# A change to a kernel

A Trainium2 kernel in raw Bass. Each change is traced through the code before it is run; then its result is given, and at the end why.

## The inputs

The reference program's inputs, by name, type and shape:

~~~text
x: float32 [4, 128, 64, 64]
L0_conv_Wq: float32 [128, 128]
L0_conv_bq: float32 [128]
L0_conv_Wk: float32 [128, 128]
L0_conv_bk: float32 [128]
L1_conv_w1: float32 [16, 128]
L1_conv_in_gamma: float32 [16]
L1_conv_in_beta: float32 [16]
L1_conv_w2: float32 [1152, 16]
L1_conv_b2: float32 [1152]
L2_conv_dw_w: float32 [128, 1, 7, 7]
L2_conv_dw_b: float32 [128]
L2_conv_ln_g: float32 [128]
L2_conv_ln_b: float32 [128]
L2_conv_w1: float32 [512, 128]
L2_conv_b1: float32 [512]
L2_conv_w2: float32 [128, 512]
L2_conv_b2: float32 [128]
L2_conv_ls: float32 [128]
L3_conv_offset_w: float32 [27, 128, 3, 3]
L3_conv_offset_b: float32 [27]
L3_conv_weight: float32 [128, 128, 3, 3]
L3_conv_bias: float32 [128]
L3_conv_gamma: float32 [128]
L3_conv_beta: float32 [128]
L3_conv_run_mean: float32 [128]
L3_conv_run_var: float32 [128]
~~~

## The kernel

This version passes the check below. Parts that the changes do not touch are left out, as marked.

~~~python
from contextlib import ExitStack
import concourse.bass as bass
from concourse import mybir
F32 = mybir.dt.float32
BF16 = mybir.dt.bfloat16
I32 = mybir.dt.int32
U32 = mybir.dt.uint32
ALU = mybir.AluOpType
ACT = mybir.ActivationFunctionType
AX = mybir.AxisListType
N, C, H, W = 4, 128, 64, 64
L = H * W
CH = 512
NCH = L // CH
ROWS = CH // W
T = L // 128
TB = CH // 128
PAD = 3
HP = H + 2 * PAD
# ... lines 20 to 27 left out
NOFF = 27
TW = W + 2
# ... lines 30 to 46 left out
def build(nc, x, wq, wk, l1w1, l1w2, l1gb, l2w1, l2w2, offw, offb, dcnw, vecs, out):
    ctx = ExitStack()
    with ctx:
# ... lines 50 to 63 left out
        fold = sb("fold", [128, NOFF])
# ... lines 65 to 67 left out
        offb_s = sb("offb_s", [NOFF, 1])
        dcnw_s = sb("dcnw_s", [C, K1, C])
        vec = sb("vec", [C, NVEC])
        ident = sb("ident", [128, 128])
# ... lines 72 to 83 left out
        xn = sb("xn", [C, HP, HP])
        regk = sb("regk", [C, L])
        regq = sb("regq", [C, L])
# ... lines 87 to 98 left out
        xst = sb("xst", [C, 2, CH])
# ... lines 100 to 128 left out
        om = regq[:, 0:T * NOFF].rearrange("p (t o) -> p t o", o=NOFF)
        wrk = [regq[:, T * NOFF + a * WKN:T * NOFF + (a + 1) * WKN].rearrange("p (t k) -> p t k", k=K1)
               for a in range(11)]
        t_sb = regq
        z_all = regq
        offw_s = regq[:, 0:K1 * NOFF].rearrange("p (k o) -> p k o", o=NOFF)
        om54 = val[:].rearrange("p a k c -> p (a k c)")[:, 0:2 * CH].rearrange("p (u n) -> p u n", u=2)
        xt = valt[:].rearrange("p k n -> p (k n)")[:, 0:T * C]
# ... lines 137 to 150 left out
        P = [psum[:, b, :] for b in range(8)]
        TAIL, TAIL_TR, TAIL_CV = (N - 1) * T, P[0:3], P[4:6]
        O, ST, MX, TR, AUX = P[0:2], P[2:4], P[4:6], P[6:8], P[7]
        ST_FIRST = (P[2], P[3], P[6])
        def rows(c):
            return shifted(c, 0, 0)
        def shifted(c, dy, dx, image=None):
            image = xn if image is None else image
            if isinstance(c, int):
                r0 = PAD + ROWS * c + dy
                return image[:, r0:r0 + ROWS, PAD + dx:PAD + dx + W]
            return image[:, bass.ds(c * ROWS + (PAD + dy), ROWS), PAD + dx:PAD + dx + W]
# ... lines 163 to 165 left out
        def cols(t, c, w=CH):
            if isinstance(c, int):
                return t[:, c * w:(c + 1) * w]
            return t[:, bass.ds(c * w, w)]
        def patches(j, k):
            slot = j % TB
            if slot < 2:
                return G[:, slot, k, :]
            if k == K1 - 1:
                return xlf[:, (slot - 2) * PATCH:(slot - 1) * PATCH]
            return (regq, x_cur)[slot - 2][:, k * PATCH:(k + 1) * PATCH]
        def gathered(j):
            return s[f"gat{j % TB}"]
        def landed(m, j):
            return 16 * K1 * (T // TB * m + j // TB + 1)
        def begin(j):
            return 15 * j // 2
        def gather_at(j, k):
            return begin(j) - 12 + 5 * k // 6
        def tile_at(step, offset):
            for j in range(T):
                if begin(j) + offset == step:
                    return j
            return None
        def not_first(n):
            return not (isinstance(n, int) and n == 0)
        def as_rows(ap):
            return ap.rearrange("p (r w) -> p r w", w=W)
        def wait_alone(eng, semaphore, value):
            if not isinstance(value, int):
                value = eng.to_reg(value)
                eng.wait_ge(semaphore, 1)
            eng.wait_ge(semaphore, value)
        s = {name: sem(name) for name in (
            "w_in pool_setup dve_setup pe_setup b2_rows b2_in bn_ve bn_pow zeroed "
            "x_in gn_stats gn_grp gn_dev gn_ve gn_pow gn_ready gn_xn "
            "k_ps k_rdy kh_rdy kl_rdy vt_ps vt_rdy c0_rdy ql_rdy xh_zero xh_rdy xl_rdy offw_rdy "
            "q_ps q_rdy mx_ps mx_red mh_rdy sh_ps m_rdy si_ps si_rdy sh_add "
# ... lines 204 to 210 stand in the diff
        weights5 = [pair for at in range(0, 5 * RED, RED)
                    for pair in ((l1w1_s[:, at:at + RED], l1w1), (w2st[at:at + RED], l1w2),
                                 (l1gb_s[at:at + RED, :], l1gb))]
        WEIGHTS = len(weights) + len(weights5)
        block = ctx.enter_context(nc.Block())
        @block.sync
        def _(sp):
            sp.sem_inc(s["fin_out"], 16)
            sp.dma_start(x_cur[:], x[0]).then_inc(s["x_in"], 16)
            for dst, src in weights:
                sp.dma_start(dst, src).then_inc(s["w_in"], 16)
            wait_alone(sp, s["pool_setup"], 1)
            for dst, src in weights5:
                sp.dma_start(dst, src).then_inc(s["w_in"], 16)
            tab = table.rearrange("(y x) e -> y x e", x=TW)
            edge = (0, TW - 2, TW - 1)
            for q, part in enumerate([tab[a] for a in edge] + [tab[:, a, :] for a in edge]):
                sp.dma_start(part, slots[0:TW, 0, :]).then_inc(s["zeroed"], 16)
                sp.wait_ge(s["zeroed"], 16 * (q + 1))
            def residual_rows(n, i):
                src = x[n] if isinstance(n, int) else x[bass.ds(n, 1)].rearrange("o c l -> (o c) l")
                src = src.rearrange("(i t a) (q c) -> i (a q) t c", t=TB, a=TB, c=C)[i]
                sp.dma_start(xres.rearrange("p (t c) -> p t c", c=C), src).then_inc(s["xres_in"], 16)
            def attention_store(n, i):
                sp.wait_ge(s["ob_done"], NCH * n + i + 1)
                dst = attn_out.rearrange("(i t p) c -> i p t c", t=TB, p=128)[i]
                sp.dma_start(dst, ob[:].rearrange("p (t c) -> p t c", c=C)).then_inc(s["r_out"], 16)
            def attention_load(n, first, stop):
                sp.dma_start(x_cur[first:stop, :], attn_out.rearrange("(a b) c -> a (b c)", a=C)[first:stop])\
                    .then_inc(s["r_in"], 16)
            def dcn_load(g):
                sp.dma_start(xr[:], cols(x3_store, g)).then_inc(s["xr_in"], 16)
            def dcn_store(m, g):
                Gb = m * NCH + g
                sp.wait_ge(s["fin"], Gb + 1)
                dst = out[m] if isinstance(m, int) else out[bass.ds(m, 1)].rearrange("a c l -> (a c) l")
                sp.dma_start(cols(dst, g), fo[:]).then_inc(s["fin_out"], 16)
                if g + 1 < NCH:
                    dcn_load(g + 1)
            def sample(n, dcn, more):
                if dcn:
                    dcn_load(0)
                    wait_alone(sp, s["idx_rdy"], n)
                residual_rows(n, 0)
                for i in range(NCH):
# ... lines 256 to 260 left out
                    if i == NCH - 1:
                        wait_alone(sp, s["gn_xn"], 4 * (4 * n + 1))
# ... lines 263 to 272 left out
                wait_alone(sp, s["xa"], NCH * (n + 1) + 2)
                sp.wait_ge(s["fin"], NCH * n)
                sp.dma_start(x3_store, x_cur[:]).then_inc(s["x3_out"], 16)
                wait_alone(sp, s["x3_out"], 16 * (n + 1))
                if more:
                    next_x(n + 1)
                wait_alone(sp, s["val_rdy"], T * n + 2)
                tb = table.rearrange("(a h x) e -> h x a e", h=2, x=TW)
                for half in range(2):
                    wait_alone(sp, s["xt_ev"], NCH * n + (half + 1) * NCH // 2 + 2)
                    for cy in range(2):
                        for cx in range(2):
                            for h in range(2):
                                y0 = h + 1 - cy
                                a0 = y0 // 2 + half * T // 2
                                dst = tb[y0 % 2, 1 - cx:1 - cx + W, a0:a0 + T // 2,
                                         (2 * cy + cx) * C:(2 * cy + cx + 1) * C]
                                src = xt.rearrange("p (t c) -> p t c", c=C)[h * W:(h + 1) * W,
                                                                            half * T // 2:(half + 1) * T // 2]
                                sp.dma_start(dst, src).then_inc(s["tbl_w"], 16)
            def next_x(n):
                wait_alone(sp, s["xh_rdy"], 8 * n)
                sp.dma_start(x_cur[:], x[n] if isinstance(n, int)
                             else x[bass.ds(n, 1)].rearrange("a c l -> (a c) l")).then_inc(s["x_in"], 16)
            sample(0, False, True)
            for n in range(1, N - 1):
                sample(n, True, True)
            sample(N - 1, True, False)
            dcn_load(0)
            for i in range(NCH):
                dcn_store(N - 1, i)
            wait_alone(sp, s["tbl_w"], 256 * N)
            wait_alone(sp, s["fin_out"], 16 * NCH * N + 16)
        @block.tensor
# ... lines 307 to 313 stand in the diff
            for f in range(FT):
                last = mm(P[0][:, f:f + 1], l2w1_s[:, f * 128:(f + 1) * 128], vec[:, LNB:LNB + 1],
                          start=True, stop=True)
            last.then_inc(s["pe_setup"], 1)
            nc.tensor.transpose(P[1][0:K1, 0:C], vec[:, L1B:L1B + K1], ident[:]).then_inc(s["pe_setup"], 1)
            pe.wait_ge(s["dve_setup"], 1)
            def group_norm(gi):
                pe.wait_ge(s["gn_stats"], gi + 1)
                mm(O[0][:, 0:1], gavg[:], gst[:, 0:1], start=True, stop=True).then_inc(s["gn_grp"], 1)
                pe.wait_ge(s["gn_dev"], gi + 1)
                mm(O[1][:, 0:1], gavg[:], gst[:, 3:4], start=True, stop=True).then_inc(s["gn_grp"], 1)
            def q_project(n, i):
                if i == 1:
                    pe.wait_ge(s["ql_rdy"], NCH * n + 1)
                elif i > 1:
                    pe.wait_ge(s["xs_done"], NCH * n + i - 1)
                mm(AUX, wq_s[:], rows(i), start=True, stop=True).then_inc(s["q_ps"], 1)
            def key_chunk(n, c):
                wait_alone(pe, s["gn_xn"], 16 * n + c // 2 + 1)
                if c >= 2:
                    pe.wait_ge(s["k_rdy"], NCH * n + c - 1)
                mm(ST[c % 2], wk_s[:], rows(c), start=True, stop=True).then_inc(s["k_ps"], 1)
            def value_transposes(n, c):
                pe.wait_ge(s["kl_rdy"], NCH * n + c + 1)
                if c >= 2:
                    pe.wait_ge(s["vt_rdy"], NCH * n + c - 1)
                dst = O[c % 2].bitcast(BF16)
                for part, keys in enumerate((kh, kl)):
                    for t in range(TB):
                        at, tile = (TB * part + t) * 128, slice((TB * c + t) * 128, (TB * c + t + 1) * 128)
                        last = nc.tensor.transpose(dst[:, at:at + 128], keys[:, tile], identb[:])
                last.then_inc(s["vt_ps"], 1)
            def first_maxima(n, mc):
                pe.wait_ge(s["kh_rdy"], NCH * n + mc + 1)
# ... lines 348 to 354 left out
            def max_scores(n, at):
# ... lines 356 to 361 left out
                mm(MX[at % 2], qh[:, q0:q0 + 128], kh[:, mc * CH:(mc + 1) * CH], start=True, stop=True)\
# ... lines 363 to 376 left out
            def input_rows(n, i):
# ... lines 378 to 382 left out
                for t in range(TB):
                    last = nc.tensor.transpose(AUX[:, t * 128:(t + 1) * 128], xst[:, 0, t * 128:(t + 1) * 128],
                                               ident[:])
                last.then_inc(s["xft_ps"], 1)
            def scores(n, at):
# ... lines 388 to 396 left out
                mm(bank, kh[:, tile], cols(qh, i % Q_RING), start=True, stop=False)
                mm(bank, kh[:, tile], cols(ql, i % Q_RING), start=False, stop=False)
                mm(bank, kl[:, tile], cols(qh, i % Q_RING), start=False, stop=False)
                mm(bank, ones2[:], m2[:, i % 2, :], start=False, stop=True).then_inc(s["st_rdy"], 1)
            def first_scores(at):
# ... lines 402 to 410 left out
                mm(bank, kh[:, tile], cols(qh, i % Q_RING), start=True, stop=False)
                mm(bank, kh[:, tile], cols(ql, i % Q_RING), start=False, stop=False)
                mm(bank, kl[:, tile], cols(qh, i % Q_RING), start=False, stop=True).then_inc(s["st_rdy"], 1)
# ... lines 414 to 431 left out
            def dcn_transposes(m, j, r):
# ... lines 433 to 439 left out
                for k in range(3):
                    last = nc.tensor.transpose(TR[0][:, k * 128:(k + 1) * 128], val[:, j % 2, 3 * r + k, :],
                                               ident[:])
                last.then_inc(s["tr_ps"], 1)
            def dcn_conv(m, j, r):
# ... lines 445 to 447 left out
                for k in range(3 * r, 3 * r + 3):
                    last = mm(TR[0][:, 384:512], dcnw_s[:, k, :], valt[:, k, piece],
                              start=(k == 0), stop=(k == K1 - 1))
                if r == 2:
                    last.then_inc(s["conv_ps"], 1)
            def attention(n, dcn):
                lag = 5 if dcn else 2
                wait_alone(pe, s["gn_xn"], 16 * n + 1)
# ... lines 456 to 506 left out
            def layer1(n):
                wait_alone(pe, s["gn_xn"], 4 * (4 * n + 2))
                for c in range(NCH):
                    if c >= 2:
                        pe.wait_ge(s["t_ev"], NCH * n + c - 1)
                    mm(ST[c % 2][:], l1w1_s[:], rows(c), start=True, stop=True).then_inc(s["t_ps"], 1)
                wait_alone(pe, s["tl_rdy"], NCH * n + 1)
                if not_first(n):
                    wait_alone(pe, s["res_rdy"], T * n)
                def weighted(c, i):
# ... lines 517 to 519 left out
                    for j in range(3):
                        last = mm(P[3 * (g % 2) + j], l1w2_s[:, 3 * i + j, :], cols(tb, c), start=True, stop=True)
                    last.then_inc(s["l1w"], 1)
                def add_product(c, a):
# ... lines 524 to 526 left out
                    mm(TR[c % 2], ident[:], prod[c % 3][:, a, :], start=(a == 0), stop=False)
                def add_rest(c):
                    pe.wait_ge(s["l1s"], NCH * n + c + 1)
                    mm(TR[c % 2], ident[:], pool_part[:, c % 2, :], start=False, stop=True).then_inc(s["l1a"], 1)
# ... lines 531 to 544 left out
            def layer2(n):
# ... lines 546 to 548 left out
                def step(c, u, conv=True, norm=True, result=True):
                    B = NCH * n + c
                    def taps(first, stop):
                        for k in range(first, stop):
                            for part, image in ((0, xh), (0, xl), (1, xh)):
                                last = mm(as_rows(ST[u][:]), diag(k, part),
# ... lines 555 to 561 left out
                    if norm:
                        pe.wait_ge(s["y_rdy"], B + 2)
                        pe.wait_ge(s["ln_d"], B)
                        mm(MX[0][:], cavg[:], cols(y_all, c - 1), start=True, stop=True).then_inc(s["ln_m"], 1)
                    if conv:
                        taps(10, 14)
                    if norm:
                        pe.wait_ge(s["ln_sq"], B)
                        pe.wait_ge(s["ln_ve"], B)
                        for t in range(TB):
                            last = mm(MX[1][:, t:t + 1], slots[:, L2SQ + (1 - u), t * 128:(t + 1) * 128],
                                      cavg[:, 0:1], start=True, stop=True)
                        last.then_inc(s["ln_v"], 1)
                    if result:
                        pe.wait_ge(s["me"], B)
                        pe.wait_ge(s["gl"], FT * (B - 1) + 2)
                        for f in range(FT):
                            last = mm(TR[0][:], l2w2_s[:, f, :], hid[:, u, f, :],
                                      start=(f == 0), stop=(f == FT - 1))
                        last.then_inc(s["mo"], 1)
                    if conv:
                        taps(14, 15)
                    if norm:
                        pe.wait_ge(s["ln_dg"], B)
                        pe.wait_ge(s["z_rdy"], B + 1)
                        mm(TR[1][:], cavg[:], slots[:, L2DG + (1 - u), :], start=True, stop=True)\
                            .then_inc(s["ln_bc"], 1)
                    if conv:
                        taps(15, PE_TAPS).then_inc(s["dwp"], 1)
                    if norm:
                        pe.wait_ge(s["z_rdy"], B + 2)
                        for f in range(FT):
                            pe.wait_ge(s["gl"], FT * (B - 1) + f + 1)
                            mm(O[f % 2][:], l2w1_s[:, f * 128:(f + 1) * 128], cols(z_all, c - 1),
                               start=True, stop=True).then_inc(s["hp"], 1)
                step(0, 0, norm=False, result=False)
                wait_alone(pe, s["xl_rdy"], 8 * n + 2)
                step(1, 1, result=False)
                wait_alone(pe, s["xl_rdy"], 8 * n + 4)
                with pe.Fori(1, NCH // 2) as j:
                    for u in range(2):
                        step(j * 2 + u, u)
                step(NCH, 0, conv=False)
                step(NCH + 1, 1, conv=False, norm=False)
            def layer3_prepare(n):
                def convolve(c):
                    u = c % 2
                    pe.wait_ge(s["oc_ev"], NCH * n + c + 1)
                    for k in range(K1):
                        for group, (part, image) in enumerate(((0, xh), (0, xl), (1, xh), (1, xl))):
                            last = mm(as_rows(ST[u][32 * group:32 * group + 32]), offwb[:, k, 32 * part:32 * part + 32],
                                      shifted(c, k // 3 - 1, k % 3 - 1, image), start=(k == 0), stop=(k == K1 - 1))
# ... lines 614 to 637 stand in the diff
                group_norm(4 * n + 1)
                layer1(n)
                group_norm(4 * n + 2)
                layer2(n)
                group_norm(4 * n + 3)
                layer3_prepare(n)
            sample(0, False)
            for n in range(1, N):
                sample(n, True)
            def tail_transposes(j):
                pe.wait_ge(s["val_rdy"], TAIL + j + 1 + 2)
                for r in range(3):
                    pe.wait_ge(s["tr_ev"], 3 * (TAIL + j) + r - 2 + 1)
                    for k in range(3):
                        last = nc.tensor.transpose(TAIL_TR[r][:, k * 128:(k + 1) * 128], val[:, j % 2, 3 * r + k, :],
                                                   ident[:])
                    last.then_inc(s["tr_ps"], 1)
            def tail_conv(j):
                q, t = j // TB, j % TB
                pe.wait_ge(s["tr_ev"], 3 * (TAIL + j + 1) + 1)
                if t == 0 and q >= 2:
                    pe.wait_ge(s["res_rdy"], TAIL + TB * (q - 1))
                piece = slice(t * 128, (t + 1) * 128)
                for k in range(K1):
                    last = mm(TAIL_CV[q % 2][:, piece], dcnw_s[:, k, :], valt[:, k, piece],
                              start=(k == 0), stop=(k == K1 - 1))
                last.then_inc(s["tail_ps"], 1)
            for j in range(T):
                tail_transposes(j)
                tail_conv(j)
        @block.scalar
        def _(act):
            A = nc.scalar.activation
            act.sem_inc(s["tr_ev"], 1)
# ... lines 672 to 674 left out
            act.sem_inc(s["oc_ev"], 2)
# ... lines 676 to 678 left out
            for row in range(96, 99):
                act.dma_start(w2st[row:row + 1], xst[0:K1, 0, 0:C]).then_inc(s["b2_in"], 16)
            act.wait_ge(s["dve_setup"], 1)
            def group_norm(gi, parts=False):
                act.wait_ge(s["gn_ready"], gi + 1)
                for h in range(4):
                    r = H // 4
                    src = as_rows(x_cur[:, h * r * W:(h + 1) * r * W])
                    for image, done in ((xn, "gn_xn"), (xh, "xh_rdy")) if parts else ((xn, "gn_xn"),):
                        A(image[:, PAD + h * r:PAD + (h + 1) * r, PAD:PAD + W], src, ACT.Identity,
                          bias=gst[:, 6:7], scale=gst[:, 5:6]).then_inc(s[done], 1)
            def q_evacuate(n, i):
                act.wait_ge(s["q_ps"], NCH * n + i + 1)
                A(cols(qh, i % Q_RING), AUX, ACT.Identity, bias=vec[:, BQ:BQ + 1]).then_inc(s["q_rdy"], 1)
            def shift_copy(n, i):
                act.wait_ge(s["sh_ps"], NCH * n + i + 1)
                A(m2[0:2, i % 2, :], AUX.bitcast(BF16)[0:2, 0:CH], ACT.Copy).then_inc(s["m_rdy"], 1)
            def input_copy(n, i):
# ... lines 697 to 701 left out
                A(as_rows(xst[:, 0, :]), rows(i), ACT.Copy).then_inc(s["xst_rdy"], 1)
            def image_copy(i):
                act.wait_ge(s["si_ps"], i + 1)
                A(shift_image[:, i % 2, :], AUX, ACT.Copy).then_inc(s["si_rdy"], 1)
            def exponent(n, at):
# ... lines 707 to 712 left out
                A(pt[:, at % PT_RING, :], ST[at % ST_RING] if n else ST_FIRST[at % 3], ACT.Exp, scale=SCALE).then_inc(s["exp_done"], 1)
            def values_evacuate(n, i):
# ... lines 715 to 717 left out
                for h in range(2):
                    A(osb[:, h, :], O[h][:, 0:2 * (C + 1)], ACT.Copy).then_inc(s["o_evac"], 1)
            def first_corner(m, j, part):
# ... lines 721 to 723 left out
                for k in range(3 * part, 3 * part + 3):
                    last = A(val[:, j % 2, k, :], patches(j, k)[:, 0:C], ACT.Copy, scale=w4[:, j, k:k + 1])
                if part == 2:
                    last.then_inc(s["c0_rdy"], 1)
            def second_corner(m, j, part):
                for k in range(3 * part, 3 * part + 3):
                    src = patches(j, k)[:, C:2 * C]
                    last = A(src, src, ACT.Copy, scale=w4[:, j, K1 + k:K1 + k + 1])
                if part == 2:
                    last.then_inc(s["c1_rdy"], 1)
            def dcn_evacuate(m, j, r):
                act.wait_ge(s["tr_ps"], 3 * (m * T + j) + r + 1 + 4)
                piece = slice(j % TB * 128, (j % TB + 1) * 128)
                A(valt[:, 3 * r:3 * r + 3, piece], TR[0][:, 0:384].rearrange("p (k n) -> p k n", k=3), ACT.Copy)\
                    .then_inc(s["tr_ev"], 1)
            def dcn_result(m, j):
                act.wait_ge(s["conv_ps"], m * T + j + 1)
                if j % TB == 0:
                    act.wait_ge(s["fin_out"], 16 * (m * NCH + j // TB + 1))
                A(fo[:, j % TB * 128:(j % TB + 1) * 128], TR[0][:, 384:512], ACT.Relu, bias=bn[:, 3:4],
                  scale=bn[:, 2:3]).then_inc(s["res_rdy"], 1)
            def attention(n, dcn):
                def values(c):
                    act.wait_ge(s["vt_ps"], NCH * n + c + 1)
                    A(vhl[:, :, TB * c:TB * (c + 1), 0:C],
                      O[c % 2].bitcast(BF16).rearrange("p (s t c) -> p s t c", s=2, c=C), ACT.Copy)\
                        .then_inc(s["vt_rdy"], 1)
                q_evacuate(n, 0)
                for c in range(NCH):
# ... lines 753 to 756 left out
                    A(xst[:, c % 2, :], ST[c % 2], ACT.Identity, bias=vec[:, BK:BK + 1])\
# ... lines 758 to 793 left out
            def layer1(n):
                for c in range(NCH):
                    act.wait_ge(s["t_ps"], NCH * n + c + 1)
                    A(t_sb[:, c * CH:(c + 1) * CH], ST[c % 2][:], ACT.Copy).then_inc(s["t_ev"], 1)
                act.wait_ge(s["in_ready"], n + 1)
                def reduced(c):
                    piece = slice(c * CH, (c + 1) * CH)
                    A(tb[:, piece], t_sb[:, piece], ACT.Relu, bias=isc[:, 5:6], scale=isc[:, 4:5])
                    act.drain()
                    A(t_sb[32:64, piece], t_sb[32:64, piece], ACT.Relu, bias=isc[32:64, 5:6],
                      scale=isc[32:64, 4:5]).then_inc(s["relu_rdy"], 1)
                def diagonals(first, stop):
                    for k in range(first, stop):
                        A(diag(k, 0), ident[:], ACT.Copy, scale=vec[:, DWW + k:DWW + k + 1])
                        last = A(diag(k, 1), ident[:], ACT.Copy, scale=dwl[:, k:k + 1])
# ... lines 809 to 811 left out
                for c in range(NCH):
# ... lines 813 to 815 left out
                    if c:
                        act.wait_ge(s["l1a"], NCH * n + c)
                        A(cols(x_cur, c - 1), TR[(c - 1) % 2], ACT.Copy).then_inc(s["l1f"], 1)
# ... lines 819 to 821 left out
                A(cols(x_cur, NCH - 1), TR[(NCH - 1) % 2], ACT.Copy).then_inc(s["l1f"], 1)
            def layer2(n):
                wait_alone(act, s["l1f"], NCH * (n + 1) + 2)
                def step(c, u, norm=True, result=True):
                    B = NCH * n + c
                    if norm:
                        act.wait_ge(s["ln_d"], B + 1)
                        A(slots[:, L2SQ + (1 - u), :], cols(y_all, c - 1), ACT.Square).then_inc(s["ln_sq"], 1)
                    if norm:
                        act.wait_ge(s["ln_v"], B)
                        A(ve4[:], MX[1][:, 0:TB], ACT.Identity, bias=eps[:]).then_inc(s["ln_ve"], 1)
                    if norm:
                        act.wait_ge(s["ln_rs"], B)
                        act.wait_ge(s["z_rdy"], B)
                        for t in range(TB):
                            last = A(slots[:, L2DG + (1 - u), t * 128:(t + 1) * 128], ident[:], ACT.Copy,
                                     scale=rs4[:, t:t + 1])
                        last.then_inc(s["ln_dg"], 1)
                    if result:
                        act.wait_ge(s["mo"], B + 1)
                        act.wait_ge(s["xa"], B - 1)
                        A(slots[:, L2O + u, :], TR[0][:], ACT.Identity, bias=lsb2[:], scale=vec[:, LS:LS + 1])\
                            .then_inc(s["me"], 1)
                    if norm:
                        act.wait_ge(s["mo"], B)
                        for f in range(FT):
                            act.wait_ge(s["hp"], FT * (B - 1) + f + 1)
                            A(hid[:, 1 - u, f, :], O[f % 2][:], ACT.Gelu_apprx_tanh, bias=b1f[:, f:f + 1])\
                                .then_inc(s["gl"], 1)
                step(1, 1, result=False)
                with act.Fori(1, NCH // 2) as j:
                    for u in range(2):
                        step(j * 2 + u, u)
                step(NCH, 0)
                step(NCH + 1, 1, norm=False)
            def layer3_prepare(n):
                wait_alone(act, s["gn_xn"], 4 * (4 * n + 4))
# ... lines 859 to 866 stand in the diff
                act.wait_ge(s["om_rdy"], n + 1)
                A(wrk[6], om[:, :, 18:27], ACT.Exp, scale=-1.0).then_inc(s["em_rdy"], 1)
            def sample(n, dcn):
                group_norm(4 * n)
                attention(n, dcn)
                group_norm(4 * n + 1)
                layer1(n)
                act.wait_ge(s["xh_zero"], n + 1)
                group_norm(4 * n + 2, parts=True)
                layer2(n)
                group_norm(4 * n + 3, parts=True)
                layer3_prepare(n)
            sample(0, False)
            for n in range(1, N):
                sample(n, True)
            def tail_corner(j):
                act.wait_ge(s["val_rdy"], TAIL + j + 1)
                act.wait_ge(gathered(j), landed(N - 1, j))
                act.wait_ge(s["tr_ps"], 3 * (TAIL + j) + 1)
                for k in range(K1):
                    last = A(val[:, j % 2, k, :], patches(j, k)[:, 0:C], ACT.Copy, scale=w4[:, j, k:k + 1])
                last.then_inc(s["c0_rdy"], 1)
            def tail_evacuate(j):
                if j >= TB:
                    act.wait_ge(s["tail_ps"], j - TB + 1)
                t = j % TB
                for r in range(3):
                    act.wait_ge(s["tr_ps"], 3 * (TAIL + j) + r + 1 + 4)
                    A(valt[:, 3 * r:3 * r + 3, t * 128:(t + 1) * 128],
                      TAIL_TR[r][:, 0:384].rearrange("p (k n) -> p k n", k=3), ACT.Copy).then_inc(s["tr_ev"], 1)
            def tail_result(q):
                act.wait_ge(s["tail_ps"], TB * (q + 1))
                act.wait_ge(s["fin_out"], 16 * ((N - 1) * NCH + q + 1))
                A(fo[:], TAIL_CV[q % 2][:], ACT.Relu, bias=bn[:, 3:4], scale=bn[:, 2:3]).then_inc(s["res_rdy"], TB)
            wait_alone(act, s["idx_rdy"], N)
# ... lines 902 to 911 left out
        def _(dve):
# ... lines 913 to 920 left out
            dve.sem_inc(s["ot_ev"], 2)
            dve.sem_inc(s["xt_ev"], 2)
# ... lines 923 to 933 left out
            v.tensor_copy(identb[:], ident[:])
            dve.wait_ge(s["pe_setup"], 2)
            v.tensor_copy(xst[0:K1, 0, 0:C], P[1][0:K1, 0:C]).then_inc(s["b2_rows"], 1)
            v.tensor_copy(xcol[:, 0:1], icol[:])
            v.tensor_copy(offb2[0:NOFF, :], offb_s[:])
            v.tensor_copy(offwb[:, :, 0:NOFF], offw_s)
            v.tensor_copy(dwh[:], vec[:, DWW:DWW + KT])
            dve.drain()
            v.tensor_tensor(offwb[:, :, 32:32 + NOFF], offw_s, offwb[:, :, 0:NOFF], ALU.subtract)
# ... lines 943 to 964 left out
            v.tensor_scalar(xcol[:, 1:2], xcol[:, 0:1], float(W), None, ALU.is_ge)
            dve.drain()
            v.scalar_tensor_tensor(bn[:, 3:4], bn[:, 0:1], bn[:, 2:3], vec[:, BETA:BETA + 1], ALU.mult, ALU.add)
            v.scalar_tensor_tensor(xcol[:, 2:3], xcol[:, 1:2], -float(W), xcol[:, 0:1], ALU.mult, ALU.add)
            dve.drain()
            dve.sem_inc(s["dve_setup"], 1)
            def chunk_stats(c):
                dst = bst[:, c, :] if isinstance(c, int) else bst[:, bass.ds(c, 1), :].rearrange("p a s -> p (a s)")
                v.bn_stats(dst, cols(x_cur, c))
# ... lines 974 to 989 left out
            def low_part(hi, quarters):
                for h in quarters:
                    r = slice(PAD + h * (H // 4), PAD + (h + 1) * (H // 4))
                    dve.wait_ge(s["xh_rdy"], 4 * hi + h + 1)
                    v.tensor_tensor(xl[:, r, PAD:PAD + W], xn[:, r, PAD:PAD + W], xh[:, r, PAD:PAD + W],
                                    ALU.subtract).then_inc(s["xl_rdy"], 1)
            def q_low(n, i):
                dve.wait_ge(s["q_rdy"], NCH * n + i + 1)
                v.scalar_tensor_tensor(cols(ql, i % Q_RING), AUX, vec[:, BQ:BQ + 1], cols(qh, i % Q_RING),
# ... lines 999 to 1011 left out
            def max_reduce(n, at):
                dve.wait_ge(s["mx_ps"], STEPS * n + at + 1)
                t, mc = at % T // NCH, at % NCH
                v.reduce_max(mxc[:, t, mc:mc + 1], MX[at % 2], AX.X).then_inc(s["mx_red"], 1)
                if at % T == T - 1:
                    max_finish(n, at // T)
            def input_sum(n, i):
                dve.wait_ge(s["xft_ps"], NCH * n + i + 1)
                dve.wait_ge(s["xres_in"], 16 * (NCH * n + i + 1))
                if i or not_first(n):
# ... lines 1022 to 1036 left out
            def interpolate(m, j, r):
# ... lines 1038 to 1048 left out
                else:
# ... lines 1050 to 1053 left out
                    held = G[:, slot] if slot < 2 else (regq, x_cur)[slot - 2][:, 0:joint * PATCH]\
# ... lines 1055 to 1125 left out
            def layer1(n):
# ... lines 1127 to 1144 left out
                wait_alone(dve, s["gn_xn"], 4 * (4 * n + 2))
                def products(c):
                    for i in range(3):
                        g = K1 // 3 * c + i
                        dve.wait_ge(s["l1w"], K1 // 3 * NCH * n + g + 1)
                        v.tensor_tensor(
                            prod[c % 3][:, 3 * i:3 * i + 3, :].rearrange("p k (r w) -> p k r w", w=W),
                            psum[:, 3 * (g % 2):3 * (g % 2) + 3, :].rearrange("p k (r w) -> p k r w", w=W),
# ... lines 1153 to 1166 left out
            def layer2(n):
                def step(c, u, conv=True, norm=True, result=True):
                    B = NCH * n + c
                    a, b = slots[:, L2Y + 2 * u, :], slots[:, L2Y + 2 * u + 1, :]
                    def taps(first, stop):
                        for k in range(first, stop):
# ... lines 1173 to 1175 left out
                            acc = as_rows(b if k % 2 else a)
# ... lines 1177 to 1181 left out
                                dve.drain()
                    if conv:
                        taps(0, 2)
                    if norm:
                        dve.wait_ge(s["ln_m"], B)
                        v.tensor_tensor(cols(y_all, c - 1), cols(y_all, c - 1), MX[0][:], ALU.subtract)\
                            .then_inc(s["ln_d"], 1)
                    if conv:
                        taps(2, 12)
                    if norm:
                        dve.wait_ge(s["ln_bc"], B)
                        v.scalar_tensor_tensor(cols(z_all, c - 1), cols(y_all, c - 1), float(C), TR[1][:],
                                               ALU.mult, ALU.mult).then_inc(s["z_rdy"], 1)
                    if conv:
                        taps(12, DVE_TAPS)
                    if result:
                        dve.wait_ge(s["me"], B + 1)
                        v.tensor_tensor(cols(x_cur, c - 2), cols(x_cur, c - 2), slots[:, L2O + u, :], ALU.add)\
                            .then_inc(s["xa"], 1)
                        dve.drain()
                        chunk_stats(c - 2)
                    if conv:
                        dve.wait_ge(s["dwp"], B + 1)
                        v.scalar_tensor_tensor(a, ST[u][:], vec[:, DWB:DWB + 1], a, ALU.add, ALU.add)
                        dve.drain()
                        v.tensor_tensor(cols(y_all, c), a, b, ALU.add).then_inc(s["y_rdy"], 1)
                        dve.drain()
                low_part(2 * n, (0, 1))
                step(0, 0, norm=False, result=False)
                low_part(2 * n, (2, 3))
                step(1, 1, result=False)
                with dve.Fori(1, NCH // 2) as j:
                    for u in range(2):
                        step(j * 2 + u, u)
# ... lines 1216 to 1231 stand in the diff
                wait_alone(dve, s["grid_rdy"], n + 1)
                low = []
                for axis in range(2):
                    grid, point, fl, up = wrk[7 + axis], wrk[3 * axis], wrk[3 * axis + 1], wrk[3 * axis + 2]
                    v.tensor_copy(grid, wrk[9 + axis].bitcast(I32))
                    dve.drain()
                    v.tensor_scalar(grid, grid, xcol[:, 1:2] if axis == 0 else xcol[:, 2:3], None, ALU.add)
                    dve.drain()
                    v.tensor_tensor(point, grid, om[:, :, axis:18:2], ALU.add)
                    dve.drain()
                    v.tensor_scalar(point, point, -1.0, float(H), ALU.max, ALU.min)
                    dve.drain()
                    v.tensor_copy(up.bitcast(I32), point)
                    dve.drain()
                    v.tensor_copy(fl, up.bitcast(I32))
                    dve.drain()
                    v.tensor_tensor(up, fl, point, ALU.is_gt)
                    dve.drain()
                    v.tensor_tensor(fl, fl, up, ALU.subtract)
                    dve.drain()
                    v.tensor_tensor(point, point, fl, ALU.subtract)
                    dve.drain()
                    v.tensor_scalar(up, point, -1.0, 1.0, ALU.mult, ALU.add)
                ly, y0, hy, lx, x0, hx = wrk[0:6]
                dve.drain()
                v.scalar_tensor_tensor(y0, y0, float(TW), x0, ALU.mult, ALU.add)
                dve.wait_ge(s["em_rdy"], n + 1)
                v.tensor_scalar(wrk[6], wrk[6], 1.0, None, ALU.add)
                dve.drain()
                v.reciprocal(wrk[6], wrk[6])
                v.tensor_scalar(idx[:].rearrange("p (t k) -> p t k", k=K1), y0, float(TW + 1), None, ALU.add)
                dve.drain()
                v.tensor_tensor(hy, hy, wrk[6], ALU.mult)
                v.tensor_tensor(ly, ly, wrk[6], ALU.mult)
# ... lines 1266 to 1269 left out
                dve.sem_inc(s["idx_rdy"], 1)
# ... lines 1271 to 1306 left out
        def _(pool):
            g = nc.gpsimd
            g.memset(ident[:], 0.0)
            g.memset(gavg[:], 1.0 / GROUP)
            g.memset(mhalf[:], -0.5)
            g.memset(xn[:], 0.0)
# ... lines 1313 to 1319 left out
            g.affine_select(out=ident[:], in_=ident[:], compare_op=ALU.not_equal, fill=1.0, base=0,
                            pattern=[[-1, 128]], channel_multiplier=1)
            for group in range(4):
                g.affine_select(out=fold[:], in_=fold[:], compare_op=ALU.not_equal, fill=1.0, base=-32 * group,
                                pattern=[[-1, NOFF]], channel_multiplier=1)
# ... lines 1325 to 1334 left out
            g.tensor_tensor(bn[:, 1:2], bn[:, 0:1], mhalf[:], ALU.pow).then_inc(s["bn_pow"], 1)
            pool.wait_ge(s["dve_setup"], 1)
            def group_norm(gi):
                wait_alone(pool, s["gn_ve"], gi + 1)
                g.tensor_tensor(gst[:, 5:6], gst[:, 4:5], mhalf[:], ALU.pow).then_inc(s["gn_pow"], 1)
            def keys(n):
                for c in range(NCH):
                    piece = slice(c * CH, (c + 1) * CH)
                    wait_alone(pool, s["k_rdy"], NCH * n + c + 1)
                    g.tensor_copy(kh[:, piece], xst[:, c % 2, :]).then_inc(s["kh_rdy"], 1)
                    pool.drain()
                    g.tensor_tensor(kl[:, piece], xst[:, c % 2, :], kh[:, piece], ALU.subtract)\
                        .then_inc(s["kl_rdy"], 1)
            def layer1(n):
                wait_alone(pool, s["in_ve"], n + 1)
                g.tensor_tensor(isc[:, 3:4], isc[:, 2:3], mhalf[:], ALU.pow).then_inc(s["in_pow"], 1)
                g.memset(xlf.bitcast(U32)[:, 0:XL_USED], 0)
                g.memset(vtf.bitcast(U32)[:, 0:HP * HP // 2], 0).then_inc(s["xh_zero"], 1)
                for c in range(NCH):
                    p, part = prod[c % 3], pool_part[:, c % 2, :]
                    wait_alone(pool, s["l1p"], K1 // 3 * NCH * n + K1 // 3 * (c + 1) + 2)
                    g.tensor_tensor(p[:, 4:6, :], p[:, 4:6, :], p[:, 6:8, :], ALU.add)
                    g.tensor_tensor(p[:, 8, :], p[:, 8, :], cols(x_cur, c), ALU.add)
                    pool.drain()
                    g.tensor_tensor(p[:, 4, :], p[:, 4, :], p[:, 5, :], ALU.add)
                    pool.drain()
                    if c >= 2:
                        wait_alone(pool, s["l1a"], NCH * n + c - 1)
                    g.tensor_tensor(part, p[:, 4, :], p[:, 8, :], ALU.add).then_inc(s["l1s"], 1)
            def layer2(n):
                def step(c):
                    wait_alone(pool, s["ln_ve"], NCH * n + c + 1)
                    g.tensor_tensor(rs4[:], ve4[:], mhalf[:].to_broadcast([128, TB]), ALU.pow)\
                        .then_inc(s["ln_rs"], 1)
                with pool.Fori(1, NCH + 1) as c:
                    step(c)
            def layer3_prepare(n):
                wait_alone(pool, s["xa"], NCH * (n + 1) + 2)
                g.iota(wrk[9].bitcast(I32), pattern=[[2, T], [1, 3], [0, 3]], base=-1, channel_multiplier=0)
                g.iota(wrk[10].bitcast(I32), pattern=[[0, T], [0, 3], [1, 3]], base=-1, channel_multiplier=0)
                pool.drain()
                pool.sem_inc(s["grid_rdy"], 1)
            def gather(j, k):
                g.indirect_dma_start(
                    out=patches(j, k), out_offset=None, in_=table[:],
                    in_offset=bass.IndirectOffsetOnAxis(ap=idx[:, j * K1 + k:j * K1 + k + 1], axis=0))\
                    .then_inc(gathered(j), 16)
            def low_values(n, at):
                wait_alone(pool, s["exp_done"], STEPS * n + at + 1)
                if at >= PL_RING:
                    pool.wait_ge(s["pv_done"], STEPS * n + at + 1 - PL_RING)
                stop = PL_POOL if n else PL_POOL_FIRST
                g.tensor_tensor(pl[:, at % PL_RING, 0:stop], pt[:, at % PT_RING, 0:stop],
                                ph[:, at % PT_RING, 0:stop], ALU.subtract).then_inc(s["pl_p"], 1)
            def sampling(n, first, stop):
                for j in range(T):
                    for k in range(K1):
                        if first <= gather_at(j, k) < stop:
                            if k == 0 and j == TB - 1:
                                wait_alone(pool, s["gn_xn"], 4 * (4 * n + 1))
                            if k == 0 and j >= TB:
                                wait_alone(pool, s["val_rdy"], (n - 1) * T + j - TB + 1 + 2)
                            gather(j, k)
            def sample(n, dcn):
                group_norm(4 * n)
                keys(n)
                if dcn:
                    wait_alone(pool, s["idx_rdy"], n)
                    wait_alone(pool, s["tbl_w"], 256 * n)
                    sampling(n, gather_at(0, 0), 0)
                low_values(n, 0)
                for at in range(STEPS):
                    if at + 1 < STEPS:
# ... lines 1408 to 1419 left out
            wait_alone(pool, s["idx_rdy"], N)
            wait_alone(pool, s["tbl_w"], 256 * N)
            wait_alone(pool, s["x3_out"], 16 * N)
# ... lines 1423 to 1426 left out
def kernel(**inputs):
# ... lines 1428 to 1432 left out
    laid = {
# ... lines 1434 to 1441 left out
        "offw": a["L3_conv_offset_w"].reshape(NOFF, C, K1).transpose(1, 2, 0),
        "offb": a["L3_conv_offset_b"].reshape(NOFF, 1),
# ... lines 1444 to 1459 left out
    return r.results[0]["out_0"].reshape(N, C, H, W)
~~~

## The check

Each version is built for the chip and then run in the instruction-level simulator with its race detector on. The run must end, and the outputs must be finite and agree with the reference within bounds. A version can fail by a data race, a semaphore race, a deadlock, NaN or inf, wrong values, a read of memory that it has not written, or a refusal by the build. The simulator fills memory that was never written with NaN and refuses most reads of bytes that still belong to an earlier tile.

## Change 1, to the kernel above

~~~diff
--- before.py
+++ after.py
@@ -204,7 +204,7 @@
             "st_rdy exp_done pl_v pl_p pv_done xst_rdy xft_ps xs_done xres_in o_evac ob_done r_out r_in "
             "t_ps t_ev in_ve in_pow in_ready relu_rdy tl_rdy l1w l1p l1s l1a l1f "
             "diag_rdy dwp y_rdy ln_m ln_d ln_sq ln_v ln_ve ln_rs ln_dg ln_bc z_rdy hp gl mo me xa "
-            "oc_ps oc_ev ot_ps ot_ev xs_rdy xt_ps xt_ev om_rdy em_rdy grid_rdy idx_rdy x3_out tbl_w "
+            "oc_ps oc_ev ot_ps ot_ev xt_ps xt_ev om_rdy em_rdy grid_rdy idx_rdy x3_out tbl_w "
             "gat0 gat1 gat2 gat3 c1_rdy val_rdy tr_ps tr_ev conv_ps res_rdy xr_in fin fin_out tail_ps").split()}
         weights = ((wq_s[:], wq), (wk_s[:], wk), (l2w1_s[:], l2w1), (l2w2_s[:], l2w2), (offw_s, offw),
                    (offb_s[:], offb), (dcnw_s[:], dcnw), (vec[:], vecs))
@@ -307,7 +307,7 @@
         def _(pe):
             mm = nc.tensor.matmul
             pe.sem_inc(s["tr_ps"], 4)
-            for name in ("mo", "xt_ps", "ot_ps"):
+            for name in ("mo", "ot_ps"):
                 pe.sem_inc(s[name], 2)
             pe.wait_ge(s["w_in"], 16 * WEIGHTS)
             pe.wait_ge(s["pool_setup"], 1)
@@ -614,24 +614,31 @@
                     last.then_inc(s["oc_ps"], 1)
                 def turn(c):
                     u = c % 2
-                    pe.wait_ge(s["xs_rdy"], NCH * n + c + 1)
+                    wait_alone(pe, s["gn_xn"], 4 * (4 * n + 3) + c // 2 + 1)
                     pe.wait_ge(s["xt_ev"], NCH * n + c + 1)
                     for t in range(TB):
+                        r0 = PAD + ROWS * c + 2 * t
                         last = nc.tensor.transpose(TR[u][:, t * 128:(t + 1) * 128],
-                                                   xst[:, u, t * 128:(t + 1) * 128], ident[:])
+                                                   xn[:, r0:r0 + 2, PAD:PAD + W], ident[:])
                     last.then_inc(s["xt_ps"], 1)
+                def by_position(c):
+                    u = c % 2
                     pe.wait_ge(s["oc_ev"], NCH * n + c + 1 + 2)
                     pe.wait_ge(s["ot_ev"], NCH * n + c + 1)
                     for t in range(TB):
                         last = mm(MX[u][:, t * NOFF:(t + 1) * NOFF], om54[:, u, t * 128:(t + 1) * 128],
                                   fold[:], start=True, stop=True)
                     last.then_inc(s["ot_ps"], 1)
+                for c in range(4):
+                    turn(c)
                 for c in range(NCH):
                     wait_alone(pe, s["xl_rdy"], 8 * n + 4 + min(c // 2 + 2, 4))
                     convolve(c)
                     if c:
-                        turn(c - 1)
-                turn(NCH - 1)
+                        by_position(c - 1)
+                    if c + 4 < NCH:
+                        turn(c + 4)
+                by_position(NCH - 1)
             def sample(n, dcn):
                 group_norm(4 * n)
                 attention(n, dcn)
@@ -859,8 +866,6 @@
                 with act.Fori(0, NCH // 2) as j:
                     for u in range(2):
                         c = j * 2 + u
-                        act.wait_ge(s["xt_ps"], NCH * n + c + 1)
-                        A(as_rows(xst[:, u, :]), rows(c), ACT.Copy).then_inc(s["xs_rdy"], 1)
                         act.wait_ge(s["oc_ps"], NCH * n + c + 1)
                         act.wait_ge(s["ot_ps"], NCH * n + c + 1)
                         A(om54[:, u, :], ST[u][:], ACT.Identity, bias=offb2[:]).then_inc(s["oc_ev"], 1)
@@ -1216,16 +1221,23 @@
                 step(NCH, 0, conv=False)
                 step(NCH + 1, 1, conv=False, norm=False)
             def layer3_prepare(n):
-                low_part(2 * n + 1, range(4))
-                with dve.Fori(0, NCH // 2) as j:
-                    for u in range(2):
-                        c = j * 2 + u
-                        dve.wait_ge(s["xt_ps"], NCH * n + c + 1 + 2)
-                        if not_first(n):
-                            dve.wait_ge(s["conv_ps"], T * n)
-                        v.tensor_copy(cols(xt, c), TR[u][:]).then_inc(s["xt_ev"], 1)
-                        dve.wait_ge(s["ot_ps"], NCH * n + c + 1 + 2)
-                        v.tensor_copy(cols(regq, c, TB * NOFF), MX[u][:, 0:TB * NOFF]).then_inc(s["ot_ev"], 1)
+                def turned(c):
+                    dve.wait_ge(s["xt_ps"], NCH * n + c + 1)
+                    if not_first(n):
+                        dve.wait_ge(s["conv_ps"], T * n)
+                    v.tensor_copy(cols(xt, c), TR[c % 2][:]).then_inc(s["xt_ev"], 1)
+                low_part(2 * n + 1, (0, 1))
+                turned(0)
+                turned(1)
+                low_part(2 * n + 1, (2,))
+                turned(2)
+                turned(3)
+                low_part(2 * n + 1, (3,))
+                for c in range(NCH):
+                    dve.wait_ge(s["ot_ps"], NCH * n + c + 1 + 2)
+                    v.tensor_copy(cols(regq, c, TB * NOFF), MX[c % 2][:, 0:TB * NOFF]).then_inc(s["ot_ev"], 1)
+                    if c + 4 < NCH:
+                        turned(c + 4)
                 dve.drain()
                 dve.sem_inc(s["om_rdy"], 1)
             def indices(n):
~~~

### Trace

1. The diff, in order.
 - Semaphore list: `xs_rdy` is removed.
 - PE setup: `xt_ps` no longer gets its initial 2; `mo` and `ot_ps` keep theirs.
 - PE `turn(c)`: waits on `gn_xn` instead of `xs_rdy`, transposes `xn[:, r0:r0+2, PAD:PAD+W]` into TR[u] (banks 6, 7). The MX/`om54` half becomes `by_position(c)`. The order becomes four turns, then convolve, by_position(c-1), turn(c+4).
 - ACT loop: the `xt_ps` wait and the `xst` copy with its increment go.
 - DVE: `turned(c)` writes `xt` (a view of `valt`). `low_part` is split into quarters, the loop is unrolled, and the wait on `xt_ps` loses its +2.

2. Offsets of the changed semaphores. DVE waits `xt_ps >= NCH*n + c + 1`. With no initial 2, turn(c) of sample n brings the count to 8n+c+1. For n=0, c=0 this is 1; for n=3, c=7 it is 32, the final total. The printed waiters of `xt_ps` were the ACT one (removed) and the DVE one (adjusted). SP waits on `xt_ev`, whose initial 2 remains (`dve.sem_inc(s["xt_ev"], 2)`). No printed use of `xs_rdy` remains. Left-out lines could hold other uses, but none shows.

3. Does turn(c) read `xn` before ACT has written those rows? `group_norm(4*n+3, parts=True)` increments `gn_xn` once per quarter of 16 rows. Quarter h gives 4(4n+3)+h+1. Chunk c is rows 8c..8c+7, in quarter c//2. c=0 waits 4(4n+3)+1; c=3 waits +2 (rows 24..31, quarter 1); c=7 waits +4. `r0 = PAD + 8c + 2t` for t=0..3 covers two image rows each, 128 positions, the same order that `as_rows(xst)` gave. Index and wait agree.

4. Is the new operand legal? It is fp32 SBUF with 128 partitions, free dims [2 rows of step HP=70][64]. Identity is fp32 [128,128] and the output is a 128-column fp32 slice of one bank. The Trainium skill page on SBUF describes an operand as a start address with a 4-D set of steps and counts, partitions from dim 0 alone; dim 0 here steps one `xn` row. The two later dims stay inside the partition: the largest row is 3+56+6+1=66 under 70. Three-dimensional patterns already feed the moving side (`mm(AUX, wq_s[:], rows(i))` into a 2-D output). On the transposed-data side no printed line has one, so a builder's shape check is a residual risk that the code cannot settle.

5. TR banks at the first turns. turn(0) now writes bank 6 before any convolve. Earlier users: layer2's `mm(TR[0]...)`, read by ACT up to `me`, and `mm(TR[1]...)`, read by DVE up to `z_rdy`. ACT's reads precede its group_norm in its FIFO, and the last `me` feeds the `xa` addition and chunk_stats on DVE, which follow the TR[1] reads. The statistics lead to `gn_stats`, the PE group matmuls, `gn_ready` and then `gn_xn`. So the `gn_xn` wait covers both readers. Group norm itself uses O (banks 0, 1).

6. TR reuse. turn(c) waits `xt_ev >= 8n+c+1`; the count after turned(k) is 8n+k+3. turn(0), turn(1) pass at 8n+2. turn(2) needs turned(0), turn(3) needs turned(1), turn(7) needs turned(5). Each is the previous reader of the same bank.

7. Can PE and DVE block each other? DVE: low quarters 0,1 need only `xh_rdy` from ACT. turned(0), turned(1) need turns 0,1, which need ACT only; `conv_ps >= T*n` belongs to the sampling of the preceding sample's offsets and is already issued on PE. low 2, turned(2), turned(3) need turns 2,3, released by turned(0), turned(1). Then low 3.
 PE loop c=0: `xl_rdy` 8n+6 (quarters 0,1), convolve(0), turn(4) needs turned(2). c=1: convolve(1), by_position(0) needs `oc_ev` 8n+3, so ACT's copy 0, whose `ot_ps` wait is 8n+1 against an initial 2. turn(5) needs turned(3).
 c=2: `xl_rdy` 8n+7, by_position(1), turn(6) needs turned(4). DVE reaches turned(4) after `ot_ps` 8n+3, given by by_position(0), and turn(4) is already issued. c=3: `xl_rdy` 8n+8, turn(7) needs turned(5), after by_position(1). From c=4 there are no turns. The end by_position(7) waits `ot_ev` 8n+8, six copies; DVE gets through c=5 with by_position(5). No cycle closes.

8. Does removing ACT's `xt_ps` wait unprotect `om54` or ST? ACT's copy c waits `oc_ps` 8n+c+1 and `ot_ps` 8n+c+1, i.e. by_position(c-2) finished with slot c%2. convolve(c) waits `oc_ev` 8n+c+1, copy c-2 done. by_position(c) waits `ot_ev` 8n+c+1, MX copy c-2 done. These hold without the removed wait.

9. Earlier write of `xt`, that is `valt`. turned(0) now precedes convolve. Older readers of `valt` include the PE convolutions, covered by the `conv_ps` wait. Images `xh`, `xl` are still read by all eight convolutions in both orders. `x_cur`, still being read by ACT for quarters 2,3, is a separate buffer by its name. The earlier SP table reads of `xt` finished before gathering: Pool waits `tbl_w >= 256*n`, and `val_rdy` follows.

10. Who next overwrites `xn` under the PE's reads? ACT's next group_norm(4(n+1)), after its wait on `om_rdy >= n+1`. DVE gives that after turned(7), which waited for turn(7). All eight reads are complete. For `xst`, no PE read is left in layer 3. Its last attention reads by PE precede layer1's `t_ps`, on which ACT waits; matmuls complete in program order per the skill's TensorE page.

11. SP's table stores wait `xt_ev` 8n+4+2 and 8n+8+2: turned(0..3) and turned(0..7), since DVE runs them in ascending order. First half is columns 0..2047, chunks 0..3. DVE writing chunks 4..7 meanwhile touches other columns.

12. `low_part` pieces: (0,1), (2,), (3,) give four increments of `xl_rdy` in the same order, total 8n+8. The one-element tuples iterate correctly.

13. Weighing: counts, bank reuse, buffer lifetime and progress all close. The riskiest new access is the PE read of `xn` across two padded rows, closed by `wait_alone(pe, s["gn_xn"], 4 * (4 * n + 3) + c // 2 + 1)` before it and `om_rdy` after it. What is left is a possible build refusal of the 3-D transpose input. A pass is the forecast.

Verdict before the run: it passes the check (chance of passing: 83 in 100).

### Result

The version was refused by the build.

~~~text
AssertionError: matmul: the stationary operand (lhsT) lowers to [[4900, 128], [70, 2], [1, 64]], which must be a [K, M] pattern with exactly one free dimension (got 3 dims including the partition dim); slice or rearrange lhsT so its free dims merge (the compiler back end: "RHS AP can only have one free dimension")
  line 651, in _: sample(0, False)
  line 650, in sample: layer3_prepare(n)
  line 633, in layer3_prepare: turn(c)
  line 621, in turn: last = nc.tensor.transpose(TR[u][:, t * 128:(t + 1) * 128],
~~~

## Trying a fix

The build refuses the stationary operand of the `nc.tensor.transpose` in `turn(c)`, reached from `sample(0, False)`. In `[[4900, 128], [70, 2], [1, 64]]`, 4900 is one 70 by 70 `xn` image, 70 is `HP`, and 2 by 64 are the two rows. The change replaced a contiguous 128-column slice of `xst` with `xn[:, r0:r0 + 2, PAD:PAD + W]`; six padding columns separate its rows, so they cannot merge. `mm(AUX, wq_s[:], rows(i))` passes because its padded image is the moving operand. A repair must give each transpose one free dimension without the staging copy. One transpose per row does: row h goes to output partitions 64h to 64h+63, the halves that the table stores read back with `h * W`. The other printed transposes use slices with one free dimension.

~~~diff
--- before.py
+++ after.py
@@ -618,7 +618,7 @@
                     pe.wait_ge(s["xt_ev"], NCH * n + c + 1)
                     for t in range(TB):
-                        r0 = PAD + ROWS * c + 2 * t
-                        last = nc.tensor.transpose(TR[u][:, t * 128:(t + 1) * 128],
-                                                   xn[:, r0:r0 + 2, PAD:PAD + W], ident[:])
+                        for h in range(2):
+                            last = nc.tensor.transpose(TR[u][h * W:(h + 1) * W, t * 128:(t + 1) * 128],
+                                                       xn[:, PAD + ROWS * c + 2 * t + h, PAD:PAD + W], ident[:])
                     last.then_inc(s["xt_ps"], 1)
                 def by_position(c):
~~~

Each stationary operand becomes `[[4900, 128], [1, 64]]`, and its output is 64 partitions by 128 columns. Eight transposes fill the same bank that four did, and `last` is still the final one, so `xt_ps` rises once per turn. Starting an output at partition 64 is the new risk, though `convolve` already writes slices at 32-partition offsets. A fault in the new order that the early refusal hid is the larger risk, but the counts and bank reuse close. Chance of passing: 86 in 100.

The patched version was refused by the build.

~~~text
DOES NOT COMPILE: (Matmult: I-7195)Source Kernel "kernel:"File "kernel.py",line 621 [INTERNAL_ERROR] [NCC_IBIR151] PSUM partition on transpose matrix multiplication outputs must be 0, got partition 64 instead!
[cut]
~~~

### A second try, on top of the first

The run shows that the first fault is gone and that its patch fell short. The operand shape is accepted, but NCC_IBIR151 wants a transpose output at PSUM partition 0 and got partition 64. Line 621 is the transpose of `turn(c)`, and 64 is `h * W` for h = 1. The output is cut, but the rule is whole. `convolve` writes at 32-partition offsets with plain matmuls, so it was no precedent. A repair needs one free dimension and an output from partition 0. In the flat image, 128 adjacent columns that end with the second row put that row on partitions 64 to 127. Their first 64 are the tail of the first row and six padding columns. Transposing the first row afterwards into partitions 0 to 63 replaces that unwanted half.

~~~diff
--- before.py
+++ after.py
@@ -618,7 +618,10 @@
                     pe.wait_ge(s["xt_ev"], NCH * n + c + 1)
                     for t in range(TB):
-                        for h in range(2):
-                            last = nc.tensor.transpose(TR[u][h * W:(h + 1) * W, t * 128:(t + 1) * 128],
-                                                       xn[:, PAD + ROWS * c + 2 * t + h, PAD:PAD + W], ident[:])
+                        r0 = PAD + ROWS * c + 2 * t
+                        end = (r0 + 1) * HP + PAD + W
+                        nc.tensor.transpose(TR[u][:, t * 128:(t + 1) * 128],
+                                            xn[:].rearrange("p h w -> p (h w)")[:, end - 128:end], ident[:])
+                        last = nc.tensor.transpose(TR[u][0:W, t * 128:(t + 1) * 128],
+                                                   xn[:, r0, PAD:PAD + W], ident[:])
                     last.then_inc(s["xt_ps"], 1)
                 def by_position(c):
~~~

Both stationary operands have one free dimension, and both outputs start at partition 0. The wide window holds only rows r0 and r0 + 1 with their padding, within the quarter awaited on `gn_xn`, so it reads nothing unwritten. The second transpose overwrites partitions 0 to 63 in queue order before `xt_ps` rises, and the count stays one per turn. The risks are an objection to the unread overwrite and a fault that the refusals hid. Chance of passing: 84 in 100.

The patched version passed the check.

The run confirms that both refusals are gone and that the version passes the simulator; it was not run on a chip. The patch cures the fault: each transpose input has one free dimension and each output starts at partition 0. The early turns stay, and so does the removal of the ACT copy. It gives up one transpose per 128 positions for two, the first half of the wide one being discarded. No other printed place needs mending.

## Why change 1 failed

The rule that decides the case comes from the build: the data input of a transpose is the stationary operand of a matmul, and that operand takes a single free dimension. Before the change, ACT packed the padded rows into `xst`, so `turn` read adjacent elements. The second refusal, which only the first try's outputs met, adds a rule for fp32 transposes like this one: the output must be written from PSUM partition 0, although the plain matmuls in `convolve` start at later quadrants.

On a chip. The build refuses this version, so no program exists and nothing reaches a chip.

The trace in hindsight. Step 4 went wrong. On the question of the operand's legality it cited `mm(AUX, wq_s[:], rows(i))`, which it rightly placed on the moving side and which says nothing about a transpose input. It did note that no printed line has such a pattern on the transposed-data side, but left this as a residual risk, and step 13 forecast a pass over it.

Two things in the printed code pointed the other way. Every other printed transpose takes data with one free dimension, for example `val[:, j % 2, 3 * r + k, :]`. The removed ACT copy `A(as_rows(xst[:, u, :]), rows(c), ACT.Copy)` packed the padded rows into such a form.

The printed transposes gave the same kind of warning about the output. All of them write from partition 0, so the first try's output at partition 64 had no precedent among them.

Step 7 has one wrong number: at c=3 the wait is `8 * n + 4 + min(3 // 2 + 2, 4)`, which is 8n+7 and not 8n+8. The value 8n+8 is first asked for at c=4, and the order still closes without a cycle. The semaphore steps play no part in either refusal.

To carry over. When a change feeds a transpose or a matmul's stationary operand from a slice with more than one free dimension, such as rows of a padded image, write out the slice's steps and counts and check that its free dimensions merge into one, and check that an fp32 transpose's output starts at PSUM partition 0; a pattern accepted as the moving operand, or an output offset accepted from a plain matmul, is no evidence for the transpose.
